# A change to a kernel

A Trainium2 kernel in raw Bass. Each change is traced through the code before it is run; then its result is given, and at the end why.

## The inputs

From the reference program:

~~~python
kernel_name = 'mk_adj_ffn_d4_adj_256_5ec9c3'
~~~

The reference program's inputs, by name, type and shape:

~~~text
x: float32 [1024, 256]
adj: int32 [1024, 1024]
L0_gnn_neigh: float32 [1024, 256]
L0_gnn_edge_emb: float32 [100000, 32]
L0_gnn_Wx1: float32 [256, 32]
L0_gnn_bx1: float32 [32]
L0_gnn_Wx2: float32 [32, 32]
L0_gnn_bx2: float32 [32]
L0_gnn_Wn1: float32 [256, 32]
L0_gnn_bn1: float32 [32]
L0_gnn_Wn2: float32 [32, 32]
L0_gnn_bn2: float32 [32]
L0_gnn_We: float32 [32, 32]
L0_gnn_be: float32 [32]
L0_gnn_Wv: float32 [256, 128]
L0_gnn_bv: float32 [128]
L0_gnn_Wfe: float32 [32, 128]
L0_gnn_bfe: float32 [128]
L0_gnn_Wfx: float32 [256, 128]
L0_gnn_bfx: float32 [128]
L0_ffn_gate_w: float32 [256, 16]
L0_ffn_gate_b: float32 [16]
L0_ffn_w1: float32 [16, 256, 512]
L0_ffn_b1: float32 [16, 512]
L0_ffn_w2: float32 [16, 512, 256]
L0_ffn_b2: float32 [16, 256]
L0_ffn_gamma: float32 [256]
L0_ffn_beta: float32 [256]
L1_gnn_W: float32 [256, 256]
L1_gnn_a_src: float32 [4, 64]
L1_gnn_a_dst: float32 [4, 64]
L1_ffn_gate_w: float32 [256, 8]
L1_ffn_gate_b: float32 [8]
L1_ffn_W1: float32 [8, 256, 512]
L1_ffn_b1: float32 [8, 512]
L1_ffn_W2: float32 [8, 512, 256]
L1_ffn_b2: float32 [8, 256]
L2_gnn_w1: float32 [256, 256]
L2_gnn_w2: float32 [256, 256]
L2_gnn_w3: float32 [256, 256]
L2_gnn_bias: float32 [256]
L2_ffn_Wr: float32 [256, 8]
L2_ffn_W1s: float32 [256, 1024]
L2_ffn_b1s: float32 [1024]
L2_ffn_W2s: float32 [1024, 256]
L2_ffn_b2s: float32 [256]
L2_ffn_W1p: float32 [8, 256, 1024]
L2_ffn_b1p: float32 [8, 1024]
L2_ffn_W2p: float32 [8, 1024, 256]
L2_ffn_b2p: float32 [8, 256]
L3_gnn_W: float32 [256, 256]
L3_gnn_a: float32 [512, 1]
L3_gnn_wtrans: float32 [512, 256]
L3_ffn_gate_w: float32 [256, 16]
L3_ffn_gate_b: float32 [16]
L3_ffn_w1: float32 [16, 256, 512]
L3_ffn_w2: float32 [16, 256, 512]
L3_ffn_w3: float32 [16, 512, 256]
~~~

## The kernel

This version passes the check below. Parts that the changes do not touch are left out, as marked.

~~~python
import concourse.bass as bass
from concourse import mybir
from contextlib import ExitStack
P = 128
N = 1024
NT = N // P
D = 256
DC = D // P
EPS = 1e-5
MASKED = -1e30
UN_NARROW, UN_WIDE = 4, 2
def build(nc, A, out, stop=99):
    F32, BF16, I32, U32 = mybir.dt.float32, mybir.dt.bfloat16, mybir.dt.int32, mybir.dt.uint32
    F32R = mybir.dt.float32r
    ALU, ACT, AX = mybir.AluOpType, mybir.ActivationFunctionType, mybir.AxisListType
    def max_tiles(experts):
        return (2 * N + experts * (P - 1)) // P
    def loop_tiles(experts, first, un):
        return -(-(first + max_tiles(experts)) // un) * un
    SLOTS = max(loop_tiles(16, 0, UN_NARROW), loop_tiles(8, NT, UN_WIDE)) * P
    xn_rows = nc.dram_tensor("xn_rows", [N, D], F32, kind="Internal").ap()
    OWN = 2 * N
    y_rows = nc.dram_tensor("y_rows", [OWN + SLOTS, D], F32, kind="Internal").ap()
    top = ExitStack()
    with top:
        def keep(name, shape, dt=F32):
            return top.enter_context(nc.sbuf_tensor(name, shape, dt))
        x = keep("x", [P, NT, D])
        xn = keep("xn", [P, NT, D + 1])
        xnT = keep("xnT", [P, DC, N])
        neg = keep("neg", [P, NT, N])
        ident = keep("ident", [P, P])
        ones_b = keep("ones_b", [P, P], BF16)
        before_b = keep("before_b", [P, P], BF16)
        iota_128 = keep("iota_128", [P, NT])
        iota_uns, lane_rows, turn_rows, part_rows = ({un: keep(f"{name}{un}", [P, 32]) for un in (UN_NARROW, UN_WIDE)}
                                                     for name in ("iota_un", "lane_row", "turn_row", "part_row"))
        before_e = keep("before_e", [P, 16, 16])
        stats = keep("stats", [P, NT, 6])
        mean_var = keep("mean_var", [P, NT, 2])
        rstd = keep("rstd", [P, NT, 1])
        power = keep("power", [P, NT, 1])
        wts = keep("wts", [P, 2, NT])
        etab = keep("etab", [1, 32], I32)
        more = keep("more", [1, 1], I32)
        table = keep("table", [P, 32 + UN_NARROW], U32)
        dest = keep("dest", [P, 32], U32)
        own = keep("own", [P, 32])
        iota_row = keep("iota_row", [P, P])
        iota_p = keep("iota_p", [P, 1])
        token_row, side_row = keep("token_row", [P, 2, NT]), keep("side_row", [P, 2, NT])
        lg = keep("lg", [P, NT, 16])
        v8 = keep("v8", [P, NT, 8])
        i8 = keep("i8", [P, NT, 8], U32)
        sems = []
        class Phase:
            def __init__(self, name):
                self.name, self.ctx = name, ExitStack()
            def __enter__(self):
                return self
            def sb(self, name, shape, dt=F32):
                return self.ctx.enter_context(nc.sbuf_tensor(f"{self.name}_{name}", shape, dt))
            def ps(self, name, shape, dt=F32):
                return self.ctx.enter_context(nc.psum_tensor(f"{self.name}_{name}", shape, dt))
            def sem(self, name):
                sems.append(nc.alloc_semaphore(f"{self.name}_{name}"))
                return sems[-1]
            def block(self):
                return self.ctx.enter_context(nc.Block(no_gpsimd_drain=True))
            def __exit__(self, *a):
                return self.ctx.__exit__(*a)
        def linker(eng, sem):
            count = [0]
            def link(ins):
                count[0] += 1
                ins.then_inc(sem, 1)
                eng.wait_ge(sem, count[0])
            return link
        def bc(ap, shape):
            return ap.to_broadcast(shape)
        def norm_gpsimd(pool, var_ready, rstd_ready):
            pool.wait_ge(var_ready, 1)
            nc.gpsimd.tensor_scalar(mean_var[:, :, 1:2], mean_var[:, :, 1:2], EPS, None, ALU.add)\
                .then_inc(rstd_ready, 1)
            pool.wait_ge(rstd_ready, 1)
            nc.gpsimd.tensor_tensor(rstd[:, :, :], mean_var[:, :, 1:2], power[:, :, :], ALU.pow)\
                .then_inc(rstd_ready, 1)
        def norm_vector(dve, link, var_ready, rstd_ready, xn_ready):
            for t in range(NT):
                ins = nc.vector.bn_stats(out=stats[:, t, :], in_=x[:, t, :])
            link(ins)
            for t in range(NT):
                ins = nc.vector.bn_aggr(out=mean_var[:, t, :], in_=stats[:, t, :])
            ins.then_inc(var_ready, 1)
            dve.wait_ge(rstd_ready, 2)
            for t in range(NT):
                nc.vector.tensor_scalar(xn[:, t, 0:D], x[:, t, :], mean_var[:, t, 0:1], rstd[:, t, :],
                                        ALU.subtract, ALU.mult).then_inc(xn_ready, 1)
        def rouse(ps, count):
            for n in range(count):
                nc.tensor.matmul(ps, ones_b[:, :], ones_b[:, :], start=True, stop=True)
        def norm_tensor(pe, tps, xn_ready, tp_ready, xnT_ready, idle=0):
            rouse(tps[1][:, 0, :], idle)
            for t in range(NT):
                pe.wait_ge(xn_ready, t + 1)
                if t >= 2:
                    pe.wait_ge(xnT_ready, t - 1)
                for c in range(DC):
                    ins = nc.tensor.transpose(tps[t % 2][:, c, :], xn[:, t, c * P:(c + 1) * P], ident[:, :])
                ins.then_inc(tp_ready, 1)
        def norm_scalar(act, tps, tp_ready, xnT_ready):
            for t in range(NT):
                act.wait_ge(tp_ready, t + 1)
                nc.scalar.activation(xnT[:, :, t * P:(t + 1) * P], tps[t % len(tps)][:, :, :], ACT.Copy)\
                    .then_inc(xnT_ready, 1)
        class Front:
# ... lines 117 to 141 left out
            def invert(self, pool, t):
# ... lines 143 to 145 left out
                pool.wait_ge(self.raised, t + 1)
                nc.gpsimd.tensor_tensor(rstd[:, t, :], mean_var[:, t, 1:2], power[:, t, :], ALU.pow)\
                    .then_inc(self.rstd_ready, 1)
            def norm(self, dve, t):
# ... lines 150 to 186 left out
        def constants(ph, neighT, neigh_loaded):
# ... lines 188 to 194 left out
            def _(sp):
                sp.dma_start(x[:, :, :], A["x"].rearrange("(t p) d -> p t d", p=P)).then_inc(loaded, 16)
                sp.dma_start(neighT[:, :, :], A["neighT"].rearrange("(c p) n -> p c n", p=P))\
                    .then_inc(neigh_loaded, 16)
                sp.wait_ge(loaded, 16)
            @block.gpsimd
            def _(pool):
                link = linker(pool, made)
                link(nc.gpsimd.memset(ident[:, :], 0.0))
                nc.gpsimd.affine_select(out=ident[:, :], in_=ident[:, :], compare_op=ALU.not_equal, fill=1.0,
                                        base=0, pattern=[[-1, P]], channel_multiplier=1)
                link(nc.gpsimd.memset(before_b[:, :], 1.0))
                nc.gpsimd.affine_select(out=before_b[:, :], in_=before_b[:, :], compare_op=ALU.is_gt, fill=0.0,
                                        base=0, pattern=[[1, P]], channel_multiplier=-1)
                nc.gpsimd.iota(iota_i[:, :], pattern=[[1, P]], base=0, channel_multiplier=0)
                link(nc.gpsimd.iota(iota_pi[:, :], pattern=[[1, 1]], base=0, channel_multiplier=1))
            @block.vector
            def _(dve):
                link = linker(dve, made_v)
                nc.vector.memset(ones_b[:, :], 1.0)
                nc.vector.memset(table[:, :], 0)
                nc.vector.memset(power[:, :, :], -0.5)
                nc.vector.memset(xn[:, :, D:D + 1], 1.0)
                dve.wait_ge(made, 3)
                nc.vector.tensor_copy(iota_p[:, :], iota_pi[:, :])
                for un in (UN_NARROW, UN_WIDE):
                    nc.vector.tensor_scalar(lane_i[un][:, :], iota_i[:, 0:32], un - 1, None, ALU.bitwise_and)
                    nc.vector.tensor_scalar(turn_i[un][:, :], iota_i[:, 0:32], un.bit_length() - 1, None,
                                            ALU.logical_shift_right)
                link(nc.vector.tensor_copy(iota_row[:, :], iota_i[:, :]))
                for k in range(2):
                    nc.vector.tensor_scalar(token_row[:, k, :], iota_row[:, 0:NT], float(P), None, ALU.mult)
                    nc.vector.memset(side_row[:, k, :], float((k + 1) * N))
                link(nc.vector.tensor_scalar(own[:, :], iota_row[:, 0:32], float(P), float(OWN), ALU.mult, ALU.add))
                nc.vector.tensor_scalar(own[:, :], own[:, :], iota_p[:, :], None, ALU.add)
                nc.vector.tensor_scalar(iota_128[:, :], iota_row[:, 0:NT], float(P), None, ALU.mult)
                for un in (UN_NARROW, UN_WIDE):
                    nc.vector.tensor_copy(lane_rows[un][:, :], lane_i[un][:, :])
                    nc.vector.tensor_copy(turn_rows[un][:, :], turn_i[un][:, :])
                    nc.vector.tensor_scalar(part_rows[un][:, :], iota_row[:, 0:32], 1.0 / un, None, ALU.mult)
                    nc.vector.tensor_scalar(iota_uns[un][:, :], iota_row[:, 0:32], float(un), None, ALU.mult)
                nc.vector.tensor_tensor(before_e[:, :, :], bc(iota_row[:, 0:16].unsqueeze(1), [P, 16, 16]),
                                        bc(iota_row[:, 0:16].unsqueeze(2), [P, 16, 16]), ALU.is_lt)
        def attention(block, ph, heads, slope, lowest, rows, rest, values, width, finish,
# ... lines 239 to 254 left out
            def _(sp):
                extra["sync"](sp)
# ... lines 257 to 295 left out
            def _(pool):
                link = linker(pool, pool_done)
                if "pool" in extra:
                    extra["pool"](pool)
                for u in range(units):
                    c = slice(u, u + 1)
                    pool.wait_ge(maxed, u + 1)
                    link(nc.gpsimd.tensor_scalar(bent[:, c], gm[:, c], -slope, rest[:, c], ALU.mult, ALU.add))
                    link(nc.gpsimd.tensor_scalar(b1[:, c], gm[:, c], -1.0, bent[:, c], ALU.mult,
                                                 ALU.max if lowest(u) else ALU.min))
                    nc.gpsimd.tensor_tensor(b2[:, c], b1[:, c], rest[:, c], ALU.subtract).then_inc(biased, 1)
                    if "pool_step" in extra:
                        extra["pool_step"](u, pool)
                if "pool_end" in extra:
                    extra["pool_end"](pool)
            @block.scalar
            def _(act):
                if "scalar" in extra:
                    extra["scalar"](act)
                def slope_of(u):
                    act.wait_ge(biased, u + 1)
                    if u >= 4:
                        act.wait_ge(shifted, u - 3)
                    nc.scalar.activation(t2[u % 4][:, :], g[u % 4][:, :], ACT.Identity, bias=b2[:, u:u + 1],
                                         scale=slope).then_inc(sloped, 1)
                def exp_of(u):
                    for hf in range(2):
                        act.wait_ge(turned, 2 * u + hf + 1)
                        if u >= 2 and hf == 0:
                            act.wait_ge(weighed, u - 1)
                        q = slice(hf * NT // 2, (hf + 1) * NT // 2)
                        nc.scalar.activation(pT[u % 2][:, q, :], tp[u % deep][:, q, :], ACT.Exp)\
                            .then_inc(exped, 1)
                ahead = 1
                slope_of(0)
                if "scalar_early" in extra:
                    slope_of(1)
                    extra["scalar_early"](act)
                    ahead = 2
                for u in range(ahead, units + 3):
                    if u >= 3:
                        exp_of(u - 3)
                    if u < units:
                        slope_of(u)
                    if "scalar_step" in extra:
                        extra["scalar_step"](u, act)
                if "scalar_end" in extra:
                    extra["scalar_end"](act)
# ... lines 344 to 381 left out
        def attend(block, ph, front, heads, slope, lowest, rows, rest, values, width, finish, scores, done, free=0,
                   settle=None, more=(), group=1):
            units = NT * heads
            def turn_at(t):
                return max(done(t) + 2, free)
            def place_at(t):
                return max(done(t) + 3, free + 1)
            def logits_at(t):
                return max(done(t) + 4, free + 2)
            def rank_at(t):
                return logits_at(t) + 1
# ... lines 393 to 447 left out
            def pool_step(u, pool):
                for t in range(NT):
                    if done(t) == u:
                        front.invert(pool, t)
# ... lines 452 to 455 left out
            def sync(sp):
                front.load(sp)
                front.store(sp)
# ... lines 459 to 465 left out
        def graph0(gate_of):
            HID, OUT, ED = 32, 128, 32
            with Phase("g0") as ph:
# ... lines 469 to 471 left out
                X_LO, N_LO = slice(HID, 2 * HID), slice(2 * HID, 3 * HID)
                V = ph.sb("V", [P, NT, OUT + 1])
                f01 = ph.sb("f01", [P, 2, OUT])
                with Phase("p0") as pp:
# ... lines 476 to 513 left out
                    ALL = 16 * len(loads)
                    @blk.sync
                    def _(sp):
                        for dst, src in loads:
                            sp.dma_start(dst, src).then_inc(loaded, 16)
                        for t in range(NT):
                            sp.dma_start(adj[:, t, :], A["adj"][t * P:(t + 1) * P, :]).then_inc(adj_loaded[t], 16)
                        for dst, src in again:
                            sp.dma_start(dst, src).then_inc(again_loaded, 16)
                        sp.wait_ge(loaded, ALL)
                        sp.wait_ge(neigh_loaded, 16)
                        sp.wait_ge(again_loaded, 16 * len(again))
# ... lines 526 to 569 left out
                    def _(pool):
                        norm_gpsimd(pool, var_ready, rstd_ready)
                    @blk.scalar
                    def _(act):
                        norm_scalar(act, tps, tp_ready, xnT_ready)
                        act.wait_ge(loaded, ALL)
                        for n, (t, ps) in enumerate(((tx, psA), (tn, psB))):
                            act.wait_ge(mm, n + 1)
                            nc.scalar.activation(t[:, :].rearrange("p (a b) -> p a b", a=2), ps[0:HID, :, :],
                                                 ACT.Tanh, bias=cols[0:HID, 2 * n:2 * n + 1]).then_inc(tanhed, 1)
                        act.wait_ge(again_loaded, 16 * len(again))
                        for n, (t, ps) in enumerate(((xa, psA), (na, psB))):
                            act.wait_ge(mm, 3 + n)
                            nc.scalar.activation(t[:, :].rearrange("p (a b) -> p a b", a=2), ps[0:3 * HID, :, :],
                                                 ACT.Identity, bias=cols[:, 2 * n + 1:2 * n + 2]).then_inc(rounded, 1)
                        act.wait_ge(mm, 5)
                        nc.scalar.activation(eatt[:, :], psA[0:2 * HID, 0, 0:2], ACT.Tanh, bias=cols[0:2 * HID, 4:5])\
                            .then_inc(tanhed, 1)
# ... lines 588 to 627 left out
                S = [ph.ps(f"S{n}", [P, 2, 512]) for n in range(2)]
                r = ph.sb("r", [P, NT])
                has = ph.sb("has", [P, NT])
# ... lines 631 to 650 left out
        def graph1(gate_of):
            H, DH, SLOPE = 4, 64, 0.2
            with Phase("g1") as ph:
                rest = ph.sb("rest", [P, NT, H])
                dst = ph.sb("dst", [P, H, N])
                V = ph.sb("V", [P, NT, H, DH + 1])
                with Phase("p1") as pp:
                    hT = pp.sb("hT", [P, DC, N])
                    w = pp.sb("w", [P, DC, D])
                    a_src = pp.sb("a_src", [P, DC, H])
                    a_dst = pp.sb("a_dst", [P, H, 1])
                    a_dstb = pp.sb("a_dstb", [P, H, P])
                    tps = [pp.ps(f"tps{n}", [P, DC, P]) for n in range(2)]
                    ps = [pp.ps(f"ps{n}", [P, 512]) for n in range(4)]
                    loaded, zeroed = pp.sem("loaded"), pp.sem("zeroed")
                    var_ready, rstd_ready = pp.sem("var_ready"), pp.sem("rstd_ready")
                    xn_ready, tp_ready, xnT_ready = pp.sem("xn"), pp.sem("tp"), pp.sem("xnT")
                    vd, mm, copied, spread = pp.sem("vd"), pp.sem("mm"), pp.sem("copied"), pp.sem("spread")
                    blk = pp.block()
                    ALL = 16 * (1 + 2 * H)
                    @blk.sync
                    def _(sp):
                        sp.dma_start(w[:, :, :], A["L1_gnn_WT"].rearrange("(c p) n -> p c n", p=P)).then_inc(loaded, 16)
                        sp.wait_ge(zeroed, 1)
                        for h in range(H):
                            part = slice(h % 2 * DH, (h % 2 + 1) * DH)
                            sp.dma_start(a_src[part, h // 2, h:h + 1], A["L1_gnn_a_src"][h, :].unsqueeze(1))\
                                .then_inc(loaded, 16)
                            sp.dma_start(a_dst[part, h, :], A["L1_gnn_a_dst"][h, :].unsqueeze(1)).then_inc(loaded, 16)
                        sp.wait_ge(loaded, ALL)
                    @blk.tensor
                    def _(pe):
                        norm_tensor(pe, tps, xn_ready, tp_ready, xnT_ready, 56)
                        pe.wait_ge(loaded, ALL)
                        pe.wait_ge(xnT_ready, NT)
                        n = 0
                        for fc in range(DC):
                            for hf in range(2):
                                for c in range(DC):
                                    ins = nc.tensor.matmul(ps[n % 4][:, :], w[:, c, fc * P:(fc + 1) * P],
                                                           xnT[:, c, hf * 512:(hf + 1) * 512],
                                                           start=(c == 0), stop=(c == DC - 1))
                                ins.then_inc(mm, 1)
                                n += 1
                        for t in range(NT):
                            pe.wait_ge(copied, n - 3)
                            for c in range(DC):
                                ins = nc.tensor.matmul(ps[n % 4][:, 0:D], xnT[:, c, t * P:(t + 1) * P], w[:, c, :],
                                                       start=(c == 0), stop=(c == DC - 1))
                            ins.then_inc(mm, 1)
                            n += 1
                        pe.wait_ge(spread, 1)
                        for h in range(H):
                            for hf in range(2):
                                pe.wait_ge(copied, n - 3)
                                nc.tensor.matmul(ps[n % 4][:, :], a_dstb[:, h, :], hT[:, h // 2, hf * 512:(hf + 1) * 512],
                                                 start=True, stop=True).then_inc(mm, 1)
                                n += 1
                        pe.wait_ge(copied, n - 3)
                        for t in range(NT):
                            for fc in range(DC):
                                ins = nc.tensor.matmul(ps[n % 4][:, t * H:(t + 1) * H], hT[:, fc, t * P:(t + 1) * P],
                                                       a_src[:, fc, :], start=(fc == 0), stop=(fc == DC - 1))
                        ins.then_inc(mm, 1)
                    @blk.gpsimd
                    def _(pool):
                        norm_gpsimd(pool, var_ready, rstd_ready)
                    @blk.scalar
                    def _(act):
                        norm_scalar(act, tps, tp_ready, xnT_ready)
                    @blk.vector
                    def _(dve):
                        link = linker(dve, vd)
                        nc.vector.memset(a_src[:, :, :], 0.0)
                        nc.vector.memset(a_dst[:, :, :], 0.0).then_inc(zeroed, 1)
                        norm_vector(dve, link, var_ready, rstd_ready, xn_ready)
                        nc.vector.memset(V[:, :, :, DH:DH + 1], 1.0)
                        dve.wait_ge(loaded, ALL)
                        nc.vector.tensor_copy(a_dstb[:, :, :], bc(a_dst[:, :, :], [P, H, P])).then_inc(spread, 1)
                        n = 0
                        for fc in range(DC):
                            for hf in range(2):
                                dve.wait_ge(mm, n + 1)
                                nc.vector.tensor_copy(hT[:, fc, hf * 512:(hf + 1) * 512], ps[n % 4][:, :])\
                                    .then_inc(copied, 1)
                                n += 1
                        for t in range(NT):
                            dve.wait_ge(mm, n + 1)
                            nc.vector.tensor_copy(V[:, t, :, 0:DH],
                                                  ps[n % 4][:, 0:D].rearrange("p (h d) -> p h d", h=H)).then_inc(copied, 1)
                            n += 1
                        for h in range(H):
                            for hf in range(2):
                                dve.wait_ge(mm, n + 1)
                                nc.vector.tensor_copy(dst[:, h, hf * 512:(hf + 1) * 512], ps[n % 4][:, :])\
                                    .then_inc(copied, 1)
                                n += 1
                        dve.wait_ge(mm, n + 1)
                        src = ps[n % 4][:, 0:NT * H].rearrange("p (t h) -> p t h", h=H)
                        nc.vector.tensor_scalar(rest[:, :, :], src, 1.0 - SLOPE, None, ALU.mult).then_inc(copied, 1)
                r, part = ph.sb("r", [P, NT, H, 1]), [ph.sb(f"part{n}", [P, H, DH]) for n in range(2)]
                tp = ph.ps("front_tp", [P, DC, P])
                psl = ph.ps("front_psl", [P, NT, gate_of[0]])
                front = Front(ph, *gate_of, [tp[:, :, :]], psl)
                block = ph.block()
                def finish(t, dve, link, o, gm):
                    link(nc.vector.reciprocal(r[:, t, :, :], o[:, :, DH:DH + 1]))
                    link(nc.vector.tensor_tensor(part[t % 2][:, :, :], o[:, :, 0:DH], bc(r[:, t, :, :], [P, H, DH]), ALU.mult))
                    return nc.vector.tensor_tensor(x[:, t, :], x[:, t, :], part[t % 2][:, :, :].rearrange("p h d -> p (h d)"),
                                                   ALU.add)
                attend(block, ph, front, H, SLOPE, lambda u: False, lambda u: dst[:, u % H, :],
                          rest[:, :, :].rearrange("p t h -> p (t h)"),
                          lambda u, c: V[:, c, u % H, :], DH + 1, finish, None, lambda t: (t + 1) * H + 3, group=H)
        def graph2(gate_of):
            KINDS = 3
            with Phase("g2") as ph:
                w = ph.sb("w", [P, DC, KINDS, D])
                high, low = (ph.sb(n, [P, NT, KINDS, D], F32R) for n in ("high", "low"))
                first12 = [ph.sb(f"first12{n}", [P, KINDS, D]) for n in range(2)]
                cut, rounded = ph.sem("cut"), ph.sem("rounded")
                bias = ph.sb("bias", [P, D])
                adjT = [ph.sb(f"adjT{n}", [P, NT, P], I32) for n in range(2)]
                mask = [ph.sb(f"mask{n}", [P, KINDS, NT, P], F32R) for n in range(2)]
                tps = [ph.ps(f"tps{n}", [P, DC, P]) for n in range(2)]
                psh = [ph.ps(f"psh{n}", [P, KINDS + 1, D]) for n in range(2)]
                pso = [ph.ps(f"pso{n}", [P, D]) for n in range(2)]
                loaded, vd, mm, split = ph.sem("loaded"), ph.sem("vd"), ph.sem("mm"), ph.sem("split")
                adjT_loaded = [ph.sem(f"adjT_loaded{n}") for n in range(2)]
                masked, summed, added = ph.sem("masked"), ph.sem("summed"), ph.sem("added")
                var_ready, rstd_ready = ph.sem("var_ready"), ph.sem("rstd_ready")
                xn_ready, tp_ready, xnT_ready = ph.sem("xn"), ph.sem("tp"), ph.sem("xnT")
                front = Front(ph, *gate_of, [q[:, :, :] for q in tps],
                              psh[0][:, 0, 0:NT * gate_of[0]].rearrange("p (t e) -> p t e", e=gate_of[0]))
# ... lines 784 to 786 left out
                def _(sp):
                    for v in range(KINDS):
                        sp.dma_start(w[:, :, v, :], A[f"L2_gnn_w{v + 1}"].rearrange("(c p) n -> p c n", p=P))\
                            .then_inc(loaded, 16)
                    sp.dma_start(bias[:, :], A["L2_gnn_bias"].unsqueeze(0).to_broadcast([P, D])).then_inc(loaded, 16)
                    for t in range(NT):
                        if t >= 2:
                            sp.wait_ge(masked, t - 1)
                        sp.dma_start(adjT[t % 2][:, :, :], adjT_v[:, :, t * P:(t + 1) * P])\
                            .then_inc(adjT_loaded[t % 2], 16)
                        if t == 1:
                            front.load(sp)
                    front.store(sp)
                @block.tensor
                def _(pe):
                    norm_tensor(pe, tps, xn_ready, tp_ready, xnT_ready, 56)
                    pe.wait_ge(loaded, 16 * (KINDS + 1))
                    for t in range(NT):
                        pe.wait_ge(xnT_ready, t + 1)
                        if t >= 2:
                            pe.wait_ge(split, t - 1)
                        for v in range(KINDS):
                            for c in range(DC):
                                ins = nc.tensor.matmul(psh[t % 2][:, v, :], xnT[:, c, t * P:(t + 1) * P],
                                                       w[:, c, v, :], start=(c == 0), stop=(c == DC - 1))
                        ins.then_inc(mm, 1)
                    pe.wait_ge(split, NT)
                    pe.wait_ge(rounded, NT)
                    for t in range(NT):
                        pe.wait_ge(masked, t + 1)
                        if t >= 2:
                            pe.wait_ge(added, t - 1)
                        for v in range(KINDS):
                            for c in range(NT):
                                for part in (high, low):
                                    ins = nc.tensor.matmul(
                                        pso[t % 2][:, :], mask[t % 2][:, v, c, :], part[:, c, v, :],
                                        start=(v == 0 and c == 0 and part is high),
                                        stop=(v == KINDS - 1 and c == NT - 1 and part is low))
                        ins.then_inc(summed, 1)
                        if t >= 2:
                            front.logits(pe, t - 2)
                        if t >= 1:
                            front.turn(pe, t - 1)
                    front.logits(pe, NT - 2)
                    front.turn(pe, NT - 1)
                    front.logits(pe, NT - 1)
                @block.gpsimd
                def _(pool):
                    norm_gpsimd(pool, var_ready, rstd_ready)
                    for t in range(NT):
                        front.invert(pool, t)
                @block.scalar
                def _(act):
                    norm_scalar(act, tps, tp_ready, xnT_ready)
                    for t in range(NT):
                        act.wait_ge(cut, t + 1)
                        nc.scalar.activation(high[:, t, :, :], first12[t % 2][:, :, :], ACT.Copy).then_inc(rounded, 1)
                    for t in range(NT):
                        front.place(act, t)
# ... lines 847 to 881 left out
                        dve.wait_ge(summed, t + 1)
                        nc.vector.tensor_tensor(x[:, t, :], x[:, t, :], pso[t % 2][:, :], ALU.add).then_inc(added, 1)
                        dve.wait_ge(added, t + 1)
                        front.moments(dve, t)
                    front.rank(dve, link, NT - 3)
                    front.norm(dve, NT - 1)
                    for t in range(NT - 2, NT):
                        front.rank(dve, link, t)
        def graph3(gate_of):
            SLOPE = 0.2
            with Phase("g3") as ph:
                rest = ph.sb("rest", [P, NT, 2])
                dst = ph.sb("dst", [P, 2, N])
                V = ph.sb("V", [P, NT, 2, D + 1])
                wt = ph.sb("wt", [P, DC, 2, D])
                wt_loaded = ph.sem("wt_loaded")
                with Phase("p3") as pp:
                    wT = pp.sb("wT", [P, DC, D])
                    a = pp.sb("a", [P, 2, DC])
                    wa = pp.sb("wa", [P, DC, 2])
                    wab = pp.sb("wab", [P, DC, P])
                    tps = [pp.ps(f"tps{n}", [P, DC, P]) for n in range(2)]
                    pd = [pp.ps(f"pd{n}", [P, 512]) for n in range(2)]
                    pw, pq = pp.ps("pw", [P, DC, 2]), pp.ps("pq", [P, NT])
                    loaded = pp.sem("loaded")
                    var_ready, rstd_ready = pp.sem("var_ready"), pp.sem("rstd_ready")
                    xn_ready, tp_ready, xnT_ready = pp.sem("xn"), pp.sem("tp"), pp.sem("xnT")
                    vd, folded, mm, spread = pp.sem("vd"), pp.sem("folded"), pp.sem("mm"), pp.sem("spread")
                    blk = pp.block()
                    @blk.sync
                    def _(sp):
                        sp.dma_start(wT[:, :, :], A["L3_gnn_WT"].rearrange("(f p) d -> p f d", p=P)).then_inc(loaded, 16)
                        sp.dma_start(a[:, :, :].rearrange("p k f -> p (k f)"), A["L3_gnn_aT"]).then_inc(loaded, 16)
                        for k in range(2):
                            sp.dma_start(wt[:, :, k, :], A["L3_gnn_wtrans"][k * D:(k + 1) * D, :]
                                         .rearrange("(c p) n -> p c n", p=P)).then_inc(wt_loaded, 16)
                        sp.wait_ge(loaded, 32)
                    @blk.tensor
                    def _(pe):
                        pe.wait_ge(loaded, 32)
                        for c in range(DC):
                            for f in range(DC):
                                ins = nc.tensor.matmul(pw[:, c, :], wT[:, f, c * P:(c + 1) * P], a[:, :, f],
                                                       start=(f == 0), stop=(f == DC - 1))
                        ins.then_inc(folded, 1)
                        norm_tensor(pe, tps, xn_ready, tp_ready, xnT_ready, 56)
                        pe.wait_ge(xnT_ready, NT)
                        pe.wait_ge(spread, 2)
                        for hf in range(2):
                            for c in range(DC):
                                ins = nc.tensor.matmul(pd[hf][:, :], wab[:, c, :], xnT[:, c, hf * 512:(hf + 1) * 512],
                                                       start=(c == 0), stop=(c == DC - 1))
                            ins.then_inc(mm, 1)
                        for t in range(NT):
                            for c in range(DC):
                                ins = nc.tensor.matmul(pq[:, t:t + 1], xnT[:, c, t * P:(t + 1) * P], wa[:, c, 0:1],
                                                       start=(c == 0), stop=(c == DC - 1))
                        ins.then_inc(mm, 1)
                    @blk.gpsimd
                    def _(pool):
                        norm_gpsimd(pool, var_ready, rstd_ready)
                    @blk.scalar
                    def _(act):
                        norm_scalar(act, tps, tp_ready, xnT_ready)
                    @blk.vector
                    def _(dve):
                        link = linker(dve, vd)
                        norm_vector(dve, link, var_ready, rstd_ready, xn_ready)
                        dve.wait_ge(folded, 1)
                        nc.vector.tensor_copy(wa[:, :, :], pw[:, :, :]).then_inc(spread, 1)
                        dve.wait_ge(spread, 1)
                        nc.vector.tensor_copy(wab[:, :, :], bc(wa[:, :, 1:2], [P, DC, P])).then_inc(spread, 1)
                        nc.vector.memset(V[:, :, 0, D:D + 1], 1.0)
                        nc.vector.memset(V[:, :, 1, D:D + 1], -1.0)
                        for hf in range(2):
                            dve.wait_ge(mm, hf + 1)
                            nc.vector.tensor_copy(dst[:, 0, hf * 512:(hf + 1) * 512], pd[hf][:, :])
                            nc.vector.tensor_scalar(dst[:, 1, hf * 512:(hf + 1) * 512], pd[hf][:, :], -1.0, None, ALU.mult)
                        dve.wait_ge(mm, 3)
                        for sign in range(2):
                            nc.vector.tensor_scalar(rest[:, :, sign], pq[:, :], (SLOPE - 1.0) if sign else (1.0 - SLOPE),
                                                    None, ALU.mult)
                r = ph.sb("r", [P, NT * 2])
                up, z, low, ex = (ph.sb(n, [P, 2, D]) for n in ("up", "z", "low", "ex"))
                pv = [ph.ps(f"pv{n}", [P, 2, D]) for n in range(2)]
                projected, placed = ph.sem("projected"), ph.sem("placed")
                low_ready, ex_ready, raised = ph.sem("low_ready"), ph.sem("ex_ready"), ph.sem("raised")
                front = Front(ph, *gate_of, [pv[0][:, 0, :].rearrange("p (c q) -> p c q", q=P)],
                              pv[1][:, 0, 0:NT * gate_of[0]].rearrange("p (t e) -> p t e", e=gate_of[0]))
                block = ph.block()
                def project(pe):
                    pe.wait_ge(wt_loaded, 32)
                    for t in range(NT):
                        if t >= 2:
                            pe.wait_ge(placed, t - 1)
                        for c in range(DC):
                            ins = nc.tensor.matmul(pv[t % 2][:, :, :], xnT[:, c, t * P:(t + 1) * P], wt[:, c, :, :],
                                                   start=(c == 0), stop=(c == DC - 1))
                        ins.then_inc(projected, 1)
                    pe.wait_ge(placed, NT)
                def place(act):
                    for t in range(NT):
                        act.wait_ge(projected, t + 1)
                        nc.scalar.activation(V[:, t, :, 0:D], pv[t % 2][:, :, :], ACT.Copy).then_inc(placed, 1)
                def finish(u, dve, link, o, gm):
                    t, sign = divmod(u, 2)
                    link(nc.vector.reciprocal(r[:, u:u + 1], o[:, 0, D:D + 1]))
                    if not sign:
                        return nc.vector.tensor_scalar(up[:, t % 2, :], o[:, 0, 0:D], r[:, u:u + 1], None, ALU.mult)
                    return nc.vector.scalar_tensor_tensor(out=z[:, t % 2, :], in0=o[:, 0, 0:D], scalar=r[:, u:u + 1],
                                                          in1=up[:, t % 2, :], op0=ALU.mult, op1=ALU.add)
                def lower(t, dve, link):
                    nc.vector.tensor_scalar(low[:, t % 2, :], z[:, t % 2, :], 0.0, None, ALU.min).then_inc(low_ready, 1)
                def elu(t, dve, link):
                    dve.wait_ge(ex_ready, t + 1)
                    link(nc.vector.scalar_tensor_tensor(out=z[:, t % 2, :], in0=z[:, t % 2, :], scalar=0.0,
                                                        in1=ex[:, t % 2, :], op0=ALU.max, op1=ALU.add))
                    nc.vector.scalar_tensor_tensor(out=x[:, t, :], in0=z[:, t % 2, :], scalar=-1.0, in1=x[:, t, :],
                                                   op0=ALU.add, op1=ALU.add).then_inc(raised, 1)
                def vector_step(u, dve, link, finished):
                    if u >= 5 and u % 2 == 1:
                        dve.wait_ge(finished, u - 3)
                        lower((u - 5) // 2, dve, link)
                    if u >= 7 and u % 2 == 1:
                        elu((u - 7) // 2, dve, link)
                def exp_step(t, act):
                    act.wait_ge(low_ready, t + 1)
                    nc.scalar.activation(ex[:, t % 2, :], low[:, t % 2, :], ACT.Exp).then_inc(ex_ready, 1)
                def scalar_step(u, act):
                    if u >= 6 and u % 2 == 0:
                        exp_step((u - 6) // 2, act)
                attend(block, ph, front, 2, SLOPE, lambda u: u % 2 == 1, lambda u: dst[:, u % 2, :],
                       rest[:, :, :].rearrange("p t h -> p (t h)"),
                       lambda u, c: V[:, c, u % 2, :], D + 1, finish, None, lambda t: 2 * t + 7,
                       settle=lambda dve, t: dve.wait_ge(raised, t + 1),
                       more={"tensor": project, "scalar_early": place, "scalar_step": scalar_step,
                             "scalar_end": lambda act: exp_step(NT - 1, act), "vector_step": vector_step,
                             "vector_end": lambda dve, link: elu(NT - 1, dve, link)})
        def gate(ph, L, E, all_probs, shared, un, function, spare, room):
            first = NT if shared else 0
            UN = un
            iota_un, lane_row, turn_row, part_row = iota_uns[UN], lane_rows[UN], turn_rows[UN], part_rows[UN]
            T = loop_tiles(E, first, UN)
            R = T - first
            ez = ph.sb("ez", [P, NT, E])
            oh = ph.sb("oh", [P, 2, NT, E])
            both = ph.sb("both", [P, NT, E], BF16)
            over = ph.sb("over", [P, E, NT])
            tiles = ph.sb("tiles", [P, E])
            prev = ph.sb("prev", [P, E, E])
            base = ph.sb("base", [P, E])
            upto = ph.sb("upto", [P, E])
            nth, start = ph.sb("nth", [P, 2, NT, E]), ph.sb("start", [P, 2, NT, E])
            pos = ph.sb("pos", [P, 2, NT], U32)
            posf = ph.sb("posf", [P, 2, NT])
            startf = ph.sb("startf", [P, 2, NT])
            slot_i, tile_i = ph.sb("slot_i", [P, 2 * NT], U32), ph.sb("tile_i", [P, 2 * NT], U32)
            slot_f = ph.sb("slot_f", [P, 2 * NT])
            POOL_SLOTS = 6
            tile_f = ph.sb("tile_f", [P, 2 * NT, 1])
            on_slot = ph.sb("on_slot", [P, 2 * NT, P], BF16)
            on_tile = ph.sb("on_tile", [P, 2 * NT, R])
            token = ph.sb("token", [P, 2 * NT, 3, R], BF16)
            side, row_f, none = (ph.sb(n, [P, R]) for n in ("side", "row_f", "none"))
            past = ph.sb("past", [1, R, E])
            et = ph.sb("et", [1, R])
            used = ph.sb("used", [P, R // UN])
            turns = ph.sb("turns", [P, 1])
            edges, above = ph.sb("edges", [P, UN - 1]), ph.sb("above", [P, 2 * NT, UN - 1])
            lane, back = ph.sb("lane", [P, 2 * NT, 1]), ph.sb("back", [P, 1])
            place, packed = ph.sb("place", [P, 2 * NT, 1]), ph.sb("packed", [1, R])
            den = ph.sb("den", [P, 3, NT])
            spent = ph.sb("spent", [P, 1])
            psr = room[0][:, 0:NT * E].rearrange("p (t e) -> p t e", e=E)
            psc = room[1][:, 0:E]
            pst = room[1][:, E:E + 3 * R].rearrange("p (k r) -> p k r", r=R)
            vd, mm, exped = ph.sem("vd"), ph.sem("mm"), ph.sem("exped")
            onehot, placed, centred = ph.sem("onehot"), ph.sem("placed"), ph.sem("centred")
            slots_known, on_slots = ph.sem("slots_known"), ph.sem("on_slots")
            on_tiles, weighted = ph.sem("on_tiles"), ph.sem("weighted")
            tiles_known, rows_known = ph.sem("tiles_known"), ph.sem("rows_known")
            def tensor_part(pe):
                pe.wait_ge(onehot, 1)
                for t in range(NT):
                    for q in range(t + 1):
                        nc.tensor.matmul(psr[:, t, :], (before_b if q == t else ones_b)[:, :], both[:, q, :],
                                         start=(q == 0), stop=(q == t))
                for q in range(NT):
                    ins = nc.tensor.matmul(psc[:, :], ones_b[:, :], both[:, q, :], start=(q == 0), stop=(q == NT - 1))
                ins.then_inc(mm, 1)
                pe.wait_ge(placed, 1)
                pe.wait_ge(weighted, 1)
                pe.wait_ge(on_slots, 1)
                for q in range(2 * NT):
                    ins = nc.tensor.matmul(pst[:, :, :], on_slot[:, q, :], token[:, q, :, :],
                                           start=(q == 0), stop=(q == 2 * NT - 1))
                ins.then_inc(mm, 1)
                rouse(spare, 72)
            def scalar_part(act):
                act.wait_ge(centred, 1)
                nc.scalar.activation(ez[:, :, :], ez[:, :, :], ACT.Exp)
                nc.scalar.activation(den[:, 0, :], den[:, 0, :], ACT.Exp).then_inc(exped, 1)
                act.wait_ge(on_tiles, 1)
                nc.scalar.activation(token[:, :, 1, :], on_tile[:, :, :], ACT.Copy, scale=iota_p[:, :]).then_inc(weighted, 1)
                nc.scalar.activation(spent[:, :], iota_p[:, :], function)
            def pool_part(pool):
                pool.wait_ge(slots_known, 1)
                for q in range(POOL_SLOTS):
                    ins = nc.gpsimd.tensor_scalar(on_slot[:, q, :], iota_row[:, :], slot_f[:, q:q + 1], None, ALU.is_equal)
                ins.then_inc(on_slots, 1)
            def vector_part(dve):
                link = linker(dve, vd)
                for k in range(2):
                    ins = nc.vector.tensor_tensor(oh[:, k, :, :], bc(iota_row[:, 0:E].unsqueeze(1), [P, NT, E]),
                                                  bc(i8[:, :, k:k + 1], [P, NT, E]), ALU.is_equal)
                link(ins)
                nc.vector.tensor_tensor(both[:, :, :], oh[:, 0, :, :], oh[:, 1, :, :], ALU.add).then_inc(onehot, 1)
                nc.vector.tensor_tensor(ez[:, :, :], lg[:, :, 0:E], bc(v8[:, :, 0:1], [P, NT, E]), ALU.subtract)
                nc.vector.tensor_tensor(den[:, 0, :], v8[:, :, 1], v8[:, :, 0], ALU.subtract).then_inc(centred, 1)
                if shared:
                    nc.vector.tensor_copy(dest[:, 0:first], own[:, 0:first])
                    nc.vector.memset(etab[0:1, 0:first], E)
                dve.wait_ge(mm, 1)
                for k in range(2):
                    ins = nc.vector.tensor_tensor(nth[:, k, :, :], oh[:, k, :, :], psr[:, :, :], ALU.mult)
                link(ins)
                link(nc.vector.tensor_reduce(posf[:, :, :], nth[:, :, :, :], AX.X, ALU.add))
                link(nc.vector.tensor_copy(pos[:, :, :], posf[:, :, :]))
                pairs = pos[:, :, :].rearrange("p k t -> p (k t)")
                link(nc.vector.tensor_scalar(slot_i[:, :], pairs, P - 1, None, ALU.bitwise_and))
                nc.vector.tensor_copy(slot_f[:, :], slot_i[:, :]).then_inc(slots_known, 1)
                nc.vector.tensor_scalar(tile_i[:, :], pairs, P.bit_length() - 1, None, ALU.logical_shift_right)
                link(nc.vector.tensor_tensor(over[:, :, :], bc(psc.unsqueeze(2), [P, E, NT]),
                                             bc(iota_128[:, :].unsqueeze(1), [P, E, NT]), ALU.is_gt))
                link(nc.vector.tensor_reduce(tiles[:, :], over[:, :, :], AX.X, ALU.add))
                link(nc.vector.tensor_tensor(prev[:, :, :], bc(tiles[:, :].unsqueeze(1), [P, E, E]),
                                             before_e[:, 0:E, 0:E], ALU.mult))
                link(nc.vector.tensor_reduce(base[:, :], prev[:, :, :], AX.X, ALU.add))
                nc.vector.tensor_tensor(upto[:, :], base[:, :], tiles[:, :], ALU.add)
                for k in range(2):
                    ins = nc.vector.tensor_tensor(start[:, k, :, :], oh[:, k, :, :], bc(base[:, :].unsqueeze(1), [P, NT, E]),
                                                  ALU.mult)
                link(ins)
                nc.vector.tensor_scalar(used[:, :], iota_un[:, 0:R // UN], upto[:, E - 1:E], None, ALU.is_lt)
                link(nc.vector.tensor_reduce(startf[:, :, :], start[:, :, :, :], AX.X, ALU.add))
                nc.vector.tensor_tensor(tile_f[:, :, 0], startf[:, :, :].rearrange("p k t -> p (k t)"), tile_i[:, :], ALU.add)
                link(nc.vector.tensor_reduce(turns[:, :], used[:, :], AX.X, ALU.add))
                nc.vector.tensor_scalar(back[:, :], turns[:, :], -1.0, 1.0 / UN, ALU.mult, ALU.add)
                link(nc.vector.tensor_scalar(edges[:, :], iota_row[:, 1:UN], turns[:, :], None, ALU.mult))
                link(nc.vector.tensor_tensor(above[:, :, :], bc(tile_f[:, :, :], [P, 2 * NT, UN - 1]),
                                             bc(edges[:, :].unsqueeze(1), [P, 2 * NT, UN - 1]), ALU.is_ge))
                link(nc.vector.tensor_reduce(lane[:, :, 0], above[:, :, :], AX.X, ALU.add))
                link(nc.vector.scalar_tensor_tensor(out=place[:, :, 0], in0=lane[:, :, 0], scalar=back[:, :],
                                                    in1=tile_f[:, :, 0], op0=ALU.mult, op1=ALU.add))
                nc.vector.tensor_tensor(on_tile[:, :, :], bc(part_row[:, 0:R].unsqueeze(1), [P, 2 * NT, R]),
                                        bc(place[:, :, :], [P, 2 * NT, R]), ALU.is_equal).then_inc(on_tiles, 1)
                dve.wait_ge(on_tiles, 1)
                for row, n in ((token_row, 0), (side_row, 2)):
                    nc.vector.tensor_tensor(token[:, :, n, :], on_tile[:, :, :],
                                                  bc(row[:, :, :].rearrange("p k t -> p (k t)").unsqueeze(2), [P, 2 * NT, R]),
                                                  ALU.mult)
                nc.vector.tensor_tensor(on_slot[:, POOL_SLOTS:, :], bc(iota_row[:, :].unsqueeze(1), [P, 2 * NT - POOL_SLOTS, P]),
                                        bc(slot_f[:, POOL_SLOTS:].unsqueeze(2), [P, 2 * NT - POOL_SLOTS, P]), ALU.is_equal)\
                    .then_inc(placed, 1)
                link(nc.vector.scalar_tensor_tensor(out=packed[:, :], in0=lane_row[0:1, 0:R], scalar=turns[0:1, :],
                                                    in1=turn_row[0:1, 0:R], op0=ALU.mult, op1=ALU.add))
                link(nc.vector.tensor_tensor(past[:, :, :], bc(upto[0:1, :].unsqueeze(1), [1, R, E]),
                                             bc(packed[:, :].unsqueeze(2), [1, R, E]), ALU.is_le))
# ... lines 1150 to 1172 left out
        def combine(ph, shared, post_norm, final, room):
            K = 3 if shared else 2
# ... lines 1175 to 1197 left out
            def rstds(pool):
                if post_norm:
                    norm_gpsimd(pool, var_ready, rstd_ready)
# ... lines 1201 to 1235 left out
        def experts(L, E, F, kind, all_probs, shared, w1_name, w2_name, b2_name, post_norm, final):
            first = NT if shared else 0
            UN = un = UN_WIDE if shared else UN_NARROW
            T = loop_tiles(E, first, UN)
            EN = E + shared
            FC = F // P
            up = 2 if kind == "silu" else 1
            function = {"relu": ACT.Relu, "gelu": ACT.Gelu, "silu": ACT.Silu}[kind]
            W1C = up * DC * F + (0 if kind == "silu" else FC)
            LEAST = (first + 2 * N // P) // UN
            HEAD = max(2, first // UN)
            LAG = UN + (2 if shared else 1)
            with Phase(f"r{L}") as pr, Phase(f"e{L}") as ph:
# ... lines 1249 to 1252 left out
                gate_tensor, gate_scalar, gate_vector, gate_pool, gate_dest, tiles_known, rows_known = \
                    gate(pr, L, E, all_probs, shared, un, function, pY[1][:, 0:P], room)
                w1 = [ph.sb(f"w1{n}", [P, W1C]) for n in range(UN)]
                w2 = [ph.sb(f"w2{n}", [P, FC * D]) for n in range(UN)]
# ... lines 1257 to 1291 left out
                def before(i, b, by):
                    return i + (b - by) // UN, (b - by) % UN
                def early(i, b, n):
                    return isinstance(i, int) and UN * i + b < n
                @block.sync
                def _(sp):
                    def guess(b):
                        return E if shared else b * E // UN
# ... lines 1300 to 1425 left out
                def _(act):
                    def step(i, b):
                        t = UN * i + b
                        act.wait_ge(w2_loaded[b], 16 * (i + 2))
                        if not early(i, b, 2):
                            act.wait_ge(y_summed, t - 1)
                        nc.scalar.activation(w2_hi[b % 2][:, :], w2[b][:, :], ACT.Copy).then_inc(w2_rounded, 1)
                        act.wait_ge(h_summed, t + 1)
                        if kind == "silu":
                            if not early(i, b, 2):
                                act.wait_ge(h_ready, t - 1)
                            nc.scalar.activation(sg[b % 2][:, :, :], pH[b % 2][:, 0:FC, :], function)\
                                .then_inc(h_gated, 1)
                        else:
                            if not early(i, b, 2):
                                act.wait_ge(h_split, t - 1)
                            for f in range(FC):
                                b1 = w1[b][:, DC * F + f:DC * F + f + 1]
                                ins = nc.scalar.activation(hT[b % 2][:, f, :], pH[b % 2][:, f, :],
                                                           function, bias=b1)
                            ins.then_inc(h_ready, 1)
                        act.wait_ge(h_ready, t + 1)
                        nc.scalar.activation(h_hi[b % 2][:, :, :], hT[b % 2], ACT.Copy).then_inc(h_rounded, 1)
                    gate_scalar(act)
                    loop(act, step)
# ... lines 1451 to 1460 left out
                    def next_rows(b, r):
                        nc.vector.tensor_copy(idx[b][:, :], table[:, bass.ds(r, 1)]).then_inc(idx_ready, 1)
# ... lines 1463 to 1517 left out
                def _(sp):
                    sp.dma_start(out.rearrange("(t p) d -> p t d", p=P), x[:, :, :]).then_inc(stored, 16)
                    sp.wait_ge(stored, 16)
        def ffn(L, E, F, kind, b2=True, all_probs=False, shared=0, post_norm=False, final=False):
            experts(L, E, F, kind, all_probs, shared, f"w1_{L}", f"w2_{L}", f"b2_{L}" if b2 else None,
                    post_norm, final)
# ... lines 1524 to 1541 left out
    def a(n):
        return np.asarray(inputs[n])
    def rows(w):
        e, k, f = w.shape
        return w.reshape(e, k // P, P, f).transpose(0, 2, 1, 3).reshape(e, P, k // P * f)
    def cols(b):
        return b.reshape(b.shape[0], -1, P).transpose(0, 2, 1)
# ... lines 1549 to 1568 left out
STOP = 99
def kernel(**inputs):
# ... lines 1571 to 1575 left out
    A = {n: nc.dram_tensor(n + "_in", v.shape, mybir.dt.from_np(v.dtype), kind="ExternalInput").ap()
         for n, v in arrays.items()}
    out = nc.dram_tensor("out", [N, D], mybir.dt.float32, kind="ExternalOutput").ap()
# ... lines 1579 to 1582 left out
~~~

## The check

Each version is built for the chip and then run in the instruction-level simulator with its race detector on. The run must end, and the outputs must be finite and agree with the reference within bounds. A version can fail by a data race, a semaphore race, a deadlock, NaN or inf, wrong values, a read of memory that it has not written, or a refusal by the build. The simulator fills memory that was never written with NaN and refuses most reads of bytes that still belong to an earlier tile. The race detector takes semaphore waits and drains, with what follows from them, as order. Queue order serves between TensorE's matmuls and transposes, except in the row-tile case below; on another engine it does not order a compute instruction's write after an earlier compute instruction's read, whatever the distance. It also counts as data races, when nothing orders them, two engines on one PSUM bank and 32-partition quadrant, reads included; two matmuls from different row tiles of one tiling mode into one bank and quadrant; and two Pool instructions in which different Q7 cores both read or both write the same 16 partitions, the cores being counted from each operand's start partition. A wait on an engine's compute instruction covers its earlier compute instructions. Most reads of SBUF or PSUM bytes last written under another tensor's name are refused, padding included.

## Change 1, to the kernel above

~~~diff
--- before.py
+++ after.py
@@ -47,7 +47,7 @@
         dest = keep("dest", [P, 32], U32)
         own = keep("own", [P, 32])
         iota_row = keep("iota_row", [P, P])
-        iota_p = keep("iota_p", [P, 1])
+        iota_p, spent = keep("iota_p", [P, 1]), keep("spent", [P, 1])
         token_row, side_row = keep("token_row", [P, 2, NT]), keep("side_row", [P, 2, NT])
         lg = keep("lg", [P, NT, 16])
         v8 = keep("v8", [P, NT, 8])
@@ -717,6 +717,7 @@
                         norm_gpsimd(pool, var_ready, rstd_ready)
                     @blk.scalar
                     def _(act):
+                        nc.scalar.activation(spent[:, :], power[:, 0, :], ACT.Exp)
                         norm_scalar(act, tps, tp_ready, xnT_ready)
                     @blk.vector
                     def _(dve):
@@ -942,6 +943,7 @@
                         norm_gpsimd(pool, var_ready, rstd_ready)
                     @blk.scalar
                     def _(act):
+                        nc.scalar.activation(spent[:, :], power[:, 0, :], ACT.Exp)
                         norm_scalar(act, tps, tp_ready, xnT_ready)
                     @blk.vector
                     def _(dve):
@@ -1051,7 +1053,6 @@
             lane, back = ph.sb("lane", [P, 2 * NT, 1]), ph.sb("back", [P, 1])
             place, packed = ph.sb("place", [P, 2 * NT, 1]), ph.sb("packed", [1, R])
             den = ph.sb("den", [P, 3, NT])
-            spent = ph.sb("spent", [P, 1])
             psr = room[0][:, 0:NT * E].rearrange("p (t e) -> p t e", e=E)
             psc = room[1][:, 0:E]
             pst = room[1][:, E:E + 3 * R].rearrange("p (k r) -> p k r", r=R)
@@ -1083,7 +1084,7 @@
                 nc.scalar.activation(den[:, 0, :], den[:, 0, :], ACT.Exp).then_inc(exped, 1)
                 act.wait_ge(on_tiles, 1)
                 nc.scalar.activation(token[:, :, 1, :], on_tile[:, :, :], ACT.Copy, scale=iota_p[:, :]).then_inc(weighted, 1)
-                nc.scalar.activation(spent[:, :], iota_p[:, :], function)
+                nc.scalar.activation(spent[:, :], power[:, 0, :], function)
             def pool_part(pool):
                 pool.wait_ge(slots_known, 1)
                 for q in range(POOL_SLOTS):
~~~

### Trace

**Step 1. The hunks in order.**
- Hunk 1 adds a kernel-long SBUF tensor `spent`, [P, 1] fp32, 4 bytes of data per partition, beside `iota_p`.
- Hunk 2, graph1's p1 scalar block: a first instruction `nc.scalar.activation(spent[:, :], power[:, 0, :], ACT.Exp)`, with no wait and no increment.
- Hunk 3: the same instruction at the head of p3's scalar block in graph3.
- Hunk 4 deletes the gate's own `spent = ph.sb("spent", [P, 1])`.
- Hunk 5, `scalar_part`: the last activation now reads `power[:, 0, :]` where it read `iota_p[:, :]`. It still writes `spent`, now the shared one.

No semaphore, PSUM bank or loop count changes.

**Step 2. Do the names resolve?** `spent` is bound in `build`, as `x` and `power` are, and `graph1`, `graph3` and `gate` are nested there. A local binding left in `gate` would make the name local, but the only printed one is the deleted line. The tensor name "spent" has no phase prefix, and the other printed `keep` names differ from it. The former tensors were named with a prefix such as `r0_`. Lines 1150 to 1172 are left out and are not guessed at.

**Step 3. Are the operands legal?** `power` is [P, NT, 1], so `power[:, 0, :]` is [128, 1], one element per partition, the form `power[:, t, :]` already takes in `invert`. The output is [128, 1]. Both are fp32 in SBUF, starting at partition 0 with a dim 0 of one row. The Trainium skill says that ScalarE reads and writes SBUF, and an ACTIVATE without pointer operands is an ordinary form. `Exp` without a bias already stands in `exp_of`. The shapes agree, so this closes.

**Step 4. Who writes `power` before the first new read?** In `constants`, the vector queue runs `nc.vector.memset(power[:, :, :], -0.5)`, which covers all eight columns under that very name. No printed line writes `power` again. Can p1's activation, having no wait, run ahead of the memset? It sits in a later block. Block boundaries must order engines here: `x` arrives by a DMA that only SP waits for, in `sp.wait_ge(loaded, 16)`, and `norm_vector` reads `x` in another block with no wait on `loaded`. The memset also precedes `made_v` links that DVE itself waits for, and graph0 and its expert block stand in between. The value is present and finite.

**Step 5. Hunk 5's read.** The line follows `act.wait_ge(on_tiles, 1)`. DVE increments `on_tiles`, and a wait on it covers DVE's earlier instructions, the `power` memset among them. So this read is ordered even without the block boundary. `iota_p` remains the scale of the Copy one line above and still has its writer.

**Step 6. Does the shared `spent` race with itself?** Earlier each gate had a tensor of its own; now ACT writes the same 4 bytes in successive blocks: gate 0, p1, gate 1, gate 2, p3, gate 3. p1 has one write and a gate has one. Within one block no second write to `spent` is printed. Between gate 1's write and p1's earlier one lie p1's block end and the whole attention block, where ACT's `sloped`, `biased` and `exped` chains run. For gate 0 to p1, ACT runs `loop(act, step)` after the gate, then the block ends. No printed instruction reads `spent`, so no write-after-read pair exists either, and the boundary of step 4 orders the writes.

**Step 7. Neighbours on ACT and on other engines.** In p1 the next ACT work is `act.wait_ge(tp_ready, 1)`, then a Copy from `tps[0]` into `xnT`: other bytes, and the new instruction touches no PSUM. GpSimd reads `power` in `norm_gpsimd` at the same time, but two SBUF reads by different engines are no conflict. No increment is added, so `xnT_ready` still reaches 8, `tp_ready` 8 and `rstd_ready` 2. No cycle can arise from an instruction that does not wait.

**Step 8. Values.** exp(-0.5) is about 0.61, and Relu, Gelu or Silu of -0.5 is finite. None of these goes on to an output. Could a changed table set spoil later activations? The Trainium skill says that the back end places a load before every activation that needs one, so a swap costs time only.

**Step 9. Space.** Four bytes, perhaps with padding, are kept throughout, and the gate phase gives the same amount back. Growth outside the experts is trivial: graph2's printed tensors and the kept ones come to about 158 KB (95,232 + about 63,000 bytes) against roughly 208 KiB.

**Step 10. Forecast.** No fault was found. The riskiest new access is p1's unguarded read of `power`. The memset in `constants`, with the block boundary that `x` already relies on, closes it. The repeated writes of `spent` fall in separate blocks on one engine and have no printed reader. The version is expected to pass.

Verdict before the run: it passes the check (chance of passing: 95 in 100).

### Result

The version passed the check. It also gave the right result on a Trainium2 chip.

## Why change 1 passed

A near version produced NaN or inf:

~~~text
NonfiniteError: dt.float32@iota_p_set:[[1, 128], [1, 1]]_acted has 39 nonfinite elements, 30.46875%
~~~

From that version to this one:

~~~diff
--- before.py
+++ after.py
@@ -718,5 +718,5 @@
                     @blk.scalar
                     def _(act):
-                        nc.scalar.activation(spent[:, :], iota_p[:, :], ACT.Exp)
+                        nc.scalar.activation(spent[:, :], power[:, 0, :], ACT.Exp)
                         norm_scalar(act, tps, tp_ready, xnT_ready)
                     @blk.vector
@@ -944,5 +944,5 @@
                     @blk.scalar
                     def _(act):
-                        nc.scalar.activation(spent[:, :], iota_p[:, :], ACT.Exp)
+                        nc.scalar.activation(spent[:, :], power[:, 0, :], ACT.Exp)
                         norm_scalar(act, tps, tp_ready, xnT_ready)
                     @blk.vector
@@ -1085,5 +1085,5 @@
                 act.wait_ge(on_tiles, 1)
                 nc.scalar.activation(token[:, :, 1, :], on_tile[:, :, :], ACT.Copy, scale=iota_p[:, :]).then_inc(weighted, 1)
-                nc.scalar.activation(spent[:, :], iota_p[:, :], function)
+                nc.scalar.activation(spent[:, :], power[:, 0, :], function)
             def pool_part(pool):
                 pool.wait_ge(slots_known, 1)
~~~

The fragile point is the operand of an `ACT.Exp` whose result nobody uses. The check refuses a nonfinite result of an activation (the message's `_acted`), so a scratch write to `spent` by `nc.scalar.activation` must be finite too. `power[:, 0, :]` holds -0.5 everywhere, from `nc.vector.memset(power[:, :, :], -0.5)`, and exp(-0.5) is about 0.607.

The near version fed the same two warm-up activations with `iota_p[:, :]`. That tensor is copied from `iota_pi`, made with `base=0, channel_multiplier=1`, so partition p holds p, 0 to 127. In fp32 exp(88) is about 1.65e38 and fits; exp(89) is about 4.49e38 and exceeds 3.40e38. Partitions 89 to 127 overflow: 39 of 128, which is 30.46875%, exactly the message's figures, and the message names `iota_p` and `_acted`.

Both graph1's and graph3's lines have this form; p1's is likely the one reported, since it runs first. The rule on nonfinite values comes from the check and the message, and the range from fp32 arithmetic. No printed line reads `spent`, so harm to an output from that near version on a chip is not shown; no chip run of it is given.

The trace in hindsight. The forecast was right. Step 8 decided it: exp(-0.5), about 0.61, is finite, with step 4 naming the memset that supplies the value. The recount agrees: graph2's printed tensors give 95,232 bytes, the kept ones 63,064 without `spent`, and `tp_ready`, `xnT_ready` and `rstd_ready` reach 8, 8 and 2. Step 4's block-boundary order was inferred from how `x` is handled, with `constants` partly left out; step 6 leaned on the same inference and on printed lines only for the absence of readers. The result shows that the race detector found no race at either point; it does not show that no left-out line reads `spent`. Step 10 named the unguarded read as the riskiest; the near version's run showed the range of the `Exp` input to be the point that broke.

To carry over. When a dummy activation is added to load a table early, check the function's value over the operand's whole range on every partition, because this check refuses inf even in an activation's scratch result that nothing reads.
